# A change to a kernel

A Trainium2 kernel in raw Bass. Each change is traced through the code before it is run; then its result is given, and at the end why.

## The inputs

From the reference program:

~~~python
kernel_name = 'mk_adj_ffn_d1_adj_r2_20ecc3'
~~~

The reference program's inputs, by name, type and shape:

~~~text
x: float32 [128, 128, 128]
adj: float32 [128, 128, 128]
L0_gnn_e_weight: float32 [128, 128]
L0_gnn_Wx: float32 [128, 128]
L0_gnn_Wh: float32 [128, 128]
L0_gnn_b: float32 [128]
L0_ffn_gate_w: float32 [128, 16]
L0_ffn_gate_b: float32 [16]
L0_ffn_w1: float32 [16, 128, 256]
L0_ffn_b1: float32 [16, 256]
L0_ffn_w2: float32 [16, 256, 128]
L0_ffn_b2: float32 [16, 128]
L0_ffn_gamma: float32 [128]
L0_ffn_beta: float32 [128]
~~~

## The kernel

This version passes the check below. Parts that the changes do not touch are left out, as marked.

~~~python
from contextlib import ExitStack
import concourse.bass as bass
from concourse import mybir
F32 = mybir.dt.float32
BF16 = mybir.dt.bfloat16
I32 = mybir.dt.int32
U32 = mybir.dt.uint32
ALU = mybir.AluOpType
ACT = mybir.ActivationFunctionType
AX_X = mybir.AxisListType.X
P = 128
QUAD = 4
NQ = P // QUAD
SLOTS = 8
UN = 4
GNN_EPS = 1e-7
LN_EPS = 1e-5
C_RSTD, C_NMR, C_W1, C_W2, C_TOKEN, C_POS1, C_POS2, C_SPARE = range(P, P + 8)
W_A = P + 8
C_Z, C_Y = P + 8, P + 8 + P
W_B = C_Y + P
NOWHERE = 1 << 20
def build(nc, x, adj, eW, Wx, Wh, b, gate_w, gate_b, w1, b1, w2, b2, gamma, beta, out):
    NE, _, F = w1.shape
    NBLK = P + NE
    NQUAD = NBLK // QUAD
    RING = 6
    NIT = NBLK + 8
    NIN = NBLK + 4
    PAIRS = NE // 2
    REGION = P * P + 2 * P
    TAIL = PAIRS * REGION
    SHIFT = 4096
    ROWS = TAIL + NE * P
    with ExitStack() as ctx:
        def sb(name, shape, dt=F32):
            return ctx.enter_context(nc.sbuf_tensor(name, shape, dt))
        front = ExitStack()
        def fsb(name, shape, dt=F32):
            return front.enter_context(nc.sbuf_tensor(name, shape, dt))
        def sem(name):
            return ctx.enter_context(nc.semaphore(name))
        bank = [ctx.enter_context(nc.psum_tensor(f"bank{i}", [P, 512], F32)) for i in range(8)]
# ... lines 44 to 98 left out
        AX = fsb("AX", [P, P, P])
        HT = fsb("HT", [P, 2, QUAD * P])
# ... lines 101 to 104 left out
        den = fsb("den", [P, QUAD])
        hot = fsb("hot", [P, 2, (QUAD + 1) * 2 * NE], BF16)
        picked = fsb("picked", [P, QUAD * 2, NE])
        x1T = fsb("x1T", [P, 2, QUAD * P])
        bnb = fsb("bnb", [P, SLOTS, QUAD, 6])
        mv = fsb("mv", [P, SLOTS, QUAD, 2])
        nrm = fsb("nrm", [P, SLOTS, QUAD])
        sc = fsb("sc", [P, 5, 2 * QUAD])
        scq = fsb("scq", [P, SLOTS, QUAD])
        bnb2 = fsb("bnb2", [P, 2, QUAD, 6])
        ve2 = fsb("ve2", [P, 2, QUAD])
        lgs = fsb("lgs", [P, 2, QUAD, NE])
        mvs = fsb("mvs", [P, 2, QUAD, 2])
        mx8 = fsb("mx8", [P, 2, QUAD, 8])
        ix8 = fsb("ix8", [P, 2, QUAD, 8], U32)
        s_ld = [sem(f"s_ld{i}") for i in range(SLOTS)]
        s_x2 = [sem(f"s_x2{i}") for i in range(UN)]
        s_w = sem("s_w")
        s_const = sem("s_const")
        s_scq = sem("s_scq")
        s_prep = sem("s_prep")
        s_prepe = sem("s_prepe")
        s_bn = sem("s_bn")
        s_st = sem("s_st")
        s_pc = sem("s_pc")
        s_xs = sem("s_xs")
        s_m1 = sem("s_m1")
        s_ae = sem("s_ae")
        s_rn = sem("s_rn")
        s_th = sem("s_th")
        s_ht = sem("s_ht")
        s_x1 = sem("s_x1")
        s_b2 = sem("s_b2")
        s_v2 = sem("s_v2")
        s_pr = sem("s_pr")
        s_r2 = sem("s_r2")
        s_keep = sem("s_keep")
        s_xt = sem("s_xt")
        s_xe = sem("s_xe")
        s_lg = sem("s_lg")
        s_l1 = sem("s_l1")
        s_l2 = sem("s_l2")
        s_mx = sem("s_mx")
        s_ix = sem("s_ix")
        s_kt = sem("s_kt")
        s_fill = sem("s_fill")
        s_fv = sem("s_fv")
        s_sct = [sem(f"s_sct{i}") for i in range(SLOTS)]
        s_dd, s_ex, s_w1, s_hot, s_nm, s_cnt, s_pos, s_sel, s_red, s_d, s_den, s_chain = (
            sem("s_" + k) for k in ("dd", "ex", "w1", "hot", "nm", "cnt", "pos", "sel", "red", "d", "den", "chain"))
        padded, starts, tables = sem("padded"), sem("starts"), sem("tables")
        padded_b, coded, s_row = sem("padded_b"), sem("coded"), sem("s_row")
        r_w, r_c, r_pool, r_b2, w2_ok = (sem(k) for k in ("r_w", "r_c", "r_pool", "r_b2", "w2_ok"))
        dram_a = nc.dram_tensor("rows_by_first", [ROWS, W_A], F32)
        dram_b = nc.dram_tensor("rows_by_second", [ROWS, W_B], F32)
        x_bt = x.rearrange("b l d -> l b d")
        a_bt = adj.rearrange("b l m -> l b m")
        block = front.enter_context(nc.Block())
        def hold(eng, semaphore, value):
            value = value if isinstance(value, int) else eng.to_reg(value)
            eng.wait_ge(s_const, 1)
            eng.wait_ge(semaphore, value)
        regs = {}
        def numbers(eng, table, most=NE - 1):
            n = regs[id(eng)] = regs.get(id(eng), 0) + 1
            four = [eng.alloc_register(f"expert{n}_{j}") for j in range(QUAD)]
            eng.reg_load(four, table)
            return [bass.RuntimeValue.of_register_unchecked(k).with_bounds(min_val=0, max_val=most) for k in four]
        def pad(eng, e0):
            for e in (e0, e0 + 4):
                for row in numbers(eng, padi[0:1, e:e + 4], ROWS - P):
                    eng.dma_start(dram_a.ap()[bass.ds(row, P), :], filler[:, 0:W_A]).then_inc(padded, 16)
        def pad_b(eng):
            for e in range(0, NE, 4):
                for row in numbers(eng, padi[0:1, NE + e:NE + e + 4], ROWS - P):
                    eng.dma_start(dram_b.ap()[bass.ds(row, P), :], filler[:, :]).then_inc(padded_b, 16)
        limit = {}
        def scatter(dst, idx, src, n):
            return nc.gpsimd.indirect_dma_start(dst, bass.IndirectOffsetOnAxis(ap=idx, axis=0), src, None,
                                                bounds_check=limit[n], oob_is_err=False)
        def beyond(q, n):
            return not (isinstance(q, int) and q < n)
        def quads(eng, body, n=UN):
            for u in range(n):
                body(u, u)
            with eng.Fori(1, NQ // n) as J:
                for u in range(n):
                    body(n * J + u, u)
        @block.sync
        def _(sp):
            for dst, src in ((eW_sb[:, :], eW), (Wx_sb[:, :], Wx), (Wh_sb[:, :], Wh),
                             (gw_sb[:, :], gate_w), (bcol[:, :], b.rearrange("(u o) -> u o", o=1)),
                             (gb_bc[:, :], gate_b.rearrange("(o e) -> o e", o=1).broadcast_to([P, NE]))):
                sp.dma_start(dst, src).then_inc(s_w, 16)
            def batches(q, u):
                if beyond(q, SLOTS):
                    sp.wait_ge(s_m1, q - SLOTS + 1)
                sp.dma_start(xq[:, u, :].rearrange("p (b d) -> p b d", b=QUAD),
                             x_bt[:, bass.ds(QUAD * q, QUAD), :]).then_inc(s_ld[u], 16)
                sp.dma_start(aq[:, u, :].rearrange("p (b d) -> p b d", b=QUAD),
                             a_bt[:, bass.ds(QUAD * q, QUAD), :]).then_inc(s_ld[u], 16)
            def tiles(q, u):
                if beyond(q, UN):
                    sp.wait_ge(s_x1, q - UN + 1)
                sp.dma_start(x2r[:, u, :].rearrange("p (i d) -> p i d", i=QUAD),
                             x[:, bass.ds(QUAD * q, QUAD), :]).then_inc(s_x2[u], 16)
            def filled(dst, w, n):
                return sp.dma_start(dst.rearrange("(i p) w -> p i w", p=P),
                                    filler[:, 0:w].rearrange("p (o w) -> p o w", o=1).broadcast_to([P, n, w]))
            quads(sp, batches, SLOTS)
            for u in range(UN):
                tiles(u, u)
            for k in range(3):
                sp.dma_start(b2k[k * NE:(k + 1) * NE, :], b2).then_inc(r_b2, 16)
            sp.dma_start(W2[:, :, :, :], w2.rearrange("e (c f) h -> f e c h", c=2)).then_inc(r_b2, 16)
            sp.wait_ge(s_fv, 1)
            filled(dram_a.ap()[TAIL:ROWS, :], W_A, NE).then_inc(s_fill, 16)
            for u in range(UN):
                tiles(UN + u, u)
            filled(dram_b.ap()[TAIL:ROWS, :], W_B, NE).then_inc(s_fill, 16)
            sp.dma_start(W1b[:, :, 0:F], w1.rearrange("e h f -> h e f")).then_inc(r_w, 16)
            for c in range(2):
                sp.dma_start(W1b[:, :, F + c], b1.rearrange("e (c f) -> c f e", c=2)[c],
                             allow_slow_non_contiguous=True).then_inc(r_w, 16)
            for dst, src in ((gm_bc, gamma), (bt_bc, beta)):
                sp.dma_start(dst[:, :], src.rearrange("(o e) -> o e", o=1).broadcast_to([P, P])).then_inc(r_w, 16)
            with sp.Fori(2, NQ // UN) as J:
                for u in range(UN):
                    tiles(UN * J + u, u)
            sp.wait_ge(starts, 1)
            pad(sp, 0)
        @block.gpsimd
        def _(pool):
            g = nc.gpsimd
            g.memset(ident[:, :], 0.0).then_inc(s_pc, 1)
            g.memset(mhalf[:, :], -0.5)
            g.memset(eps_ln[:, :], LN_EPS)
            pool.wait_ge(s_pc, 1)
            g.affine_select(out=ident[:, :], in_=ident[:, :], compare_op=ALU.not_equal, fill=1.0, base=0,
                            pattern=[[-1, P]], channel_multiplier=1).then_inc(s_pc, 1)
            pool.wait_ge(s_pc, 2)
            g.tensor_scalar(center[:, :], ident[:, :], -1.0 / P, None, ALU.add).then_inc(s_const, 1)
            g.memset(filler[:, :], 0.0).then_inc(s_pc, 1)
            pool.wait_ge(s_pc, 3)
            g.iota(filler[:, C_TOKEN:C_TOKEN + 1].bitcast(I32), [[0, 1]], base=NOWHERE, channel_multiplier=1)
            g.iota(filler[:, C_POS2:C_POS2 + 1].bitcast(I32), [[0, 1]], base=NOWHERE,
                   channel_multiplier=1).then_inc(s_fv, 1)
            g.memset(st[:, :, :, C_SPARE], 0.0).then_inc(s_row, 1)
            def scale(q, u):
                if u % 2 == 0:
                    return
                n = 3 * ((q + 1) // 2)
                pool.wait_ge(s_st, q + 1)
                g.tensor_tensor(sc[:, 1, :], mv[:, u - 1:u + 1, :, 1].rearrange("p u j -> p (u j)"), eps_ln[:, :], ALU.add)
                g.tensor_scalar(sc[:, 0, :], nrm[:, u - 1:u + 1, :].rearrange("p u j -> p (u j)"), GNN_EPS, None,
                                ALU.max).then_inc(s_pc, 1)
                pool.wait_ge(s_pc, n + 1)
                g.tensor_tensor(sc[:, 2, :], sc[:, 0, :], sc[:, 1, :], ALU.mult).then_inc(s_pc, 1)
                pool.wait_ge(s_pc, n + 2)
                g.tensor_tensor(sc[:, 3, :], sc[:, 0, :], sc[:, 2, :], ALU.mult).then_inc(s_pc, 1)
                pool.wait_ge(s_pc, n + 3)
                if beyond(q, SLOTS):
                    pool.wait_ge(s_xs, q - SLOTS + 1)
                g.tensor_tensor(scq[:, u - 1:u + 1, :].rearrange("p u j -> p (u j)"), sc[:, 3, :], mhalf[:, :],
                                ALU.pow).then_inc(s_scq, 2)
            def rstd(q, u):
                h = u % 2
                pool.wait_ge(s_v2, q + 1)
                g.tensor_tensor(st[:, u, :, C_RSTD], ve2[:, h, :], mhalf[:, 0:QUAD], ALU.pow).then_inc(s_r2, 1)
            def send(q, u):
                hold(pool, s_d, q + 1)
                for j in range(QUAD):
                    scatter(dram_a.ap(), st[:, u, j, C_POS1:C_POS1 + 1].bitcast(I32), st[:, u, j, :],
                            ROWS).then_inc(s_sct[u], 16)
            quads(pool, scale, SLOTS)
            pool.wait_ge(s_row, 1)
            for n in (P * P, ROWS):
                limit[n] = pool.to_reg(n - 1)
            g.memset(ones[:, :], 1.0).then_inc(r_pool, 1)
            g.memset(tri[:, :], 1.0).then_inc(r_pool, 1)
            g.memset(posr[:, :, :, :], 0.0).then_inc(r_pool, 1)
            pool.wait_ge(r_pool, 3)
            g.affine_select(out=tri[:, :], in_=tri[:, :], compare_op=ALU.is_gt, fill=0.0, base=0,
                            pattern=[[1, P]], channel_multiplier=-1)
            g.iota(iota_e[:, :], [[0, 2 * QUAD], [1, NE]], base=0, channel_multiplier=0,
                   allow_small_or_imprecise_dtypes=True)
            ends = posr[:, 1, QUAD, :].rearrange("p (r k o) -> p r k o", r=2, o=2)
            g.iota(ends[:, :, :, 0], [[0, 2], [REGION, PAIRS]], base=0, channel_multiplier=0,
                   allow_small_or_imprecise_dtypes=True)
            g.iota(ends[:, :, :, 1], [[0, 2], [-REGION, PAIRS]], base=1 - REGION, channel_multiplier=0,
                   allow_small_or_imprecise_dtypes=True).then_inc(r_pool, 1)
            g.iota(tok[:, :], [[1, P]], base=0, channel_multiplier=P).then_inc(r_pool, 1)
            pool.wait_ge(r_pool, 5)
            g.tensor_copy(base[:, :], posr[:, 1, QUAD, :]).then_inc(r_c, 1)
            def rest():
                g.iota(iota_b[:, :], [[P, 2]], base=0, channel_multiplier=1,
                       allow_small_or_imprecise_dtypes=True)
                g.memset(et_pe[:, :, :], 0)
                g.memset(et_act[:, :, :], 0)
                g.memset(sel[:, :, :], 0.0).then_inc(r_pool, 1)
                pool.wait_ge(r_pool, 6)
                for k in range(3):
                    g.affine_select(out=sel[:, :, :], in_=sel[:, :, :], compare_op=ALU.not_equal, fill=1.0,
                                    base=-NE * k, pattern=[[-1, NE], [0, P]],
                                    channel_multiplier=1).then_inc(r_pool, 1)
                    pool.wait_ge(r_pool, 7 + k)
            rest()
            def turn(q, u):
                if beyond(q, 1):
                    rstd(q - 1, (u - 1) % SLOTS)
                if beyond(q, 3):
                    send(q - 3, (u - 3) % SLOTS)
            quads(pool, turn, SLOTS)
            rstd(NQ - 1, SLOTS - 1)
            for k in range(3):
                send(NQ - 3 + k, SLOTS - 3 + k)
        @block.tensor
        def _(pe):
            mm = nc.tensor.matmul
            pe.wait_ge(s_w, 16 * 6)
            pe.wait_ge(s_const, 1)
# ... lines 326 to 330 left out
            def agg(q, u):
                pe.wait_ge(s_xs, q + 1)
                if beyond(q, 2):
                    pe.wait_ge(s_ae, q - 1)
                for j in range(QUAD):
                    i = mm(ps_agg[u % 2][:, j * P:(j + 1) * P], xs[:, u % 2, j * P:(j + 1) * P],
                           aq[:, u, j * P:(j + 1) * P], start=True, stop=True)
                i.then_inc(s_m1, 1)
            def turn_h(q, u):
                if beyond(q, 1):
                    pe.wait_ge(s_x1, q)
                for j in range(QUAD):
                    i = nc.tensor.transpose(ps_ht[:, j * P:(j + 1) * P], HT[:, u % 2, j * P:(j + 1) * P], ident[:, :])
                i.then_inc(s_ht, 1)
            def turn_x(q, u):
                pe.wait_ge(s_x1, q + 1)
                if beyond(q, 1):
                    pe.wait_ge(s_xe, q)
                for j in range(QUAD):
                    i = nc.tensor.transpose(ps_xt[:, j * P:(j + 1) * P], st[:, u % SLOTS, j, 0:P],
                                            ident[:, :])
                i.then_inc(s_xt, 1)
            def logits(q, u):
                pe.wait_ge(s_xe, q + 1)
                if beyond(q, 1):
                    pe.wait_ge(s_l1, q)
                for j in range(QUAD):
                    i = mm(ps_lg[:, j * NE:(j + 1) * NE], x1T[:, u % 2, j * P:(j + 1) * P], gwc[:, :],
                           start=True, stop=True)
                i.then_inc(s_lg, 1)
            def count(q, u):
                pe.wait_ge(s_hot, q + 1)
                if beyond(q, 2):
                    pe.wait_ge(s_pos, q - 1)
                o, w = ps_agg[u % 2], 2 * NE
                m = hot[:, u % 2, w:]
                mm(o[:, 0:5 * w], ones[:, :], hot[:, u % 2, :], start=True, stop=False, skip_group_check=True)
                mm(o[:, 0:4 * w], tri[:, :], m, start=False, stop=False, skip_group_check=True)
                for k in range(3, 0, -1):
                    i = mm(o[:, (5 - k) * w:5 * w], ones[:, :], m[:, 0:k * w], start=False, stop=k == 1,
                           skip_group_check=True)
                i.then_inc(s_cnt, 1)
            def fresh(q, u):
                return mm(ps_rnn[u % 2][:, :], Ec[:, :], AX[:, bass.ds(QUAD * q, QUAD), :], start=True, stop=True,
                          skip_group_check=True)
            def steps(q, u):
                for k in range(QUAD):
                    if k or beyond(q, 1):
                        pe.wait_ge(s_th, QUAD * q + k)
                        h = (u if k else u - 1) % 2
                        mm(ps_rnn[u % 2][:, k * P:(k + 1) * P], Wh_sb[:, :],
                           HT[:, h, ((k - 1) % QUAD) * P:((k - 1) % QUAD + 1) * P], start=False, stop=True,
                           skip_group_check=True).then_inc(s_rn, 1)
                    if k == 0 and not (isinstance(q, int) and q == NQ - 1):
                        fresh(q + 1, u + 1)
                    if k == 1 and beyond(q, 1):
                        turn_h(q - 1, u - 1)
                    if k == 2 and beyond(q, 3):
                        count(q - 3, u - 3)
                    if k == 2 and beyond(q, 2):
                        logits(q - 2, u - 2)
                    if k == 3 and beyond(q, 1):
                        turn_x(q - 1, u - 1)
            quads(pe, agg, SLOTS)
            pe.wait_ge(s_ae, NQ)
            fresh(0, 0).then_inc(s_rn, 1)
            for u in range(SLOTS):
                steps(u, u)
            with pe.Fori(1, NQ // SLOTS - 1) as J:
                for u in range(SLOTS):
                    steps(SLOTS * J + u, u)
            for u in range(SLOTS):
                steps(NQ - SLOTS + u, u)
            pe.wait_ge(s_th, P)
            turn_h(NQ - 1, UN - 1)
            count(NQ - 3, UN - 3)
            logits(NQ - 2, UN - 2)
            turn_x(NQ - 1, SLOTS - 1)
            logits(NQ - 1, UN - 1)
            count(NQ - 2, UN - 2)
            count(NQ - 1, UN - 1)
            pe.wait_ge(coded, 1)
            for r in range(2):
# ... lines 414 to 418 left out
        def _(act):
            a = nc.scalar.activation
            act.wait_ge(s_prep, 1)
            nc.scalar.copy(eWcT[:, :], bank[7][:, 0:P]).then_inc(s_prepe, 1)
            act.wait_ge(s_prep, 2)
            nc.scalar.copy(Ec[:, :], bank[7][:, P:2 * P])
            nc.scalar.copy(gwc[:, :], bank[7][:, 2 * P:2 * P + NE]).then_inc(s_prepe, 1)
            def scaled(q, u):
                act.wait_ge(s_scq, q + 1)
                act.wait_ge(s_ld[u], 32 * (q - u) // SLOTS + 32)
                if beyond(q, 2):
                    act.wait_ge(s_m1, q - 1)
                for j in range(QUAD):
                    i = a(xs[:, u % 2, j * P:(j + 1) * P], xq[:, u, j * P:(j + 1) * P], ACT.Identity,
                          scale=scq[:, u, j:j + 1])
                i.then_inc(s_xs, 1)
            def agg_out(q, u):
                act.wait_ge(s_m1, q + 1)
                nc.scalar.copy(AX[:, :, bass.ds(QUAD * q, QUAD)],
                               ps_agg[u % 2][:, :].rearrange("p (b t) -> p t b", b=QUAD)).then_inc(s_ae, 1)
            def first(q, u):
                scaled(q, u)
                if beyond(q, 1):
                    agg_out(q - 1, u - 1)
            def x1T_out(q, u):
                act.wait_ge(s_xt, q + 1)
                if beyond(q, 2):
                    act.wait_ge(s_lg, q - 1)
                nc.scalar.copy(x1T[:, u % 2, :], ps_xt[:, :]).then_inc(s_xe, 1)
            def exps(q, u):
                act.wait_ge(s_dd, q + 1)
                if beyond(q, 2):
                    act.wait_ge(s_w1, q - 1)
                a(ex[:, u % 2, :], dd[:, u % 2, :], ACT.Exp).then_inc(s_ex, 1)
            def steps(q, u):
                for k in range(QUAD):
                    if k == 0 and beyond(q, 2):
                        act.wait_ge(s_ht, q - 1)
                    act.wait_ge(s_rn, QUAD * q + k + 1)
                    a(HT[:, u % 2, k * P:(k + 1) * P], ps_rnn[u % 2][:, k * P:(k + 1) * P], ACT.Tanh,
                      bias=bcol[:, :]).then_inc(s_th, 1)
                    if k == 0 and beyond(q, 2):
                        x1T_out(q - 2, u - 2)
                    if k == 1 and beyond(q, 3):
                        exps(q - 3, u - 3)
            quads(act, first, SLOTS)
            agg_out(NQ - 1, UN - 1)
            quads(act, steps)
            exps(NQ - 3, UN - 3)
            x1T_out(NQ - 2, UN - 2)
            x1T_out(NQ - 1, UN - 1)
            exps(NQ - 2, UN - 2)
            exps(NQ - 1, UN - 1)
            act.wait_ge(starts, 1)
            pad(act, 8)
        @block.vector
        def _(dve):
            v = nc.vector
            def stats(q, u):
                dve.wait_ge(s_ld[u], 32 * (q - u) // SLOTS + 32)
                if beyond(q, SLOTS):
                    dve.wait_ge(s_scq, q - u % 2 - SLOTS + 2)
                for j in range(QUAD):
                    i = v.bn_stats(bnb[:, u, j, :], xq[:, u, j * P:(j + 1) * P])
                i.then_inc(s_bn, 1)
                dve.wait_ge(s_bn, q + 1)
                v.tensor_reduce(nrm[:, u, :], aq[:, u, :].rearrange("p (b d) -> p b d", b=QUAD), AX_X, ALU.add)
                for j in range(QUAD):
                    i = v.bn_aggr(mv[:, u, j, :], bnb[:, u, j, :])
                i.then_inc(s_st, 1)
            def tile_a(q, u):
                dve.wait_ge(s_ht, q + 1)
                dve.wait_ge(s_x2[u % UN], 16 * (q - u % UN) // UN + 16)
                if beyond(q, SLOTS):
                    dve.wait_ge(s_sct[u], 64 * (q - u) // SLOTS)
                v.tensor_tensor(st[:, u, :, 0:P], ps_ht[:, :].rearrange("p (i d) -> p i d", i=QUAD),
                                x2r[:, u % UN, :].rearrange("p (i d) -> p i d", i=QUAD), ALU.add).then_inc(s_x1, 1)
            def tile_b(q, u):
                dve.wait_ge(s_x1, q + 1)
                for j in range(QUAD):
                    i = v.bn_stats(bnb2[:, u % 2, j, :], st[:, u, j, 0:P])
                i.then_inc(s_b2, 1)
            def tile_b2(q, u):
                if beyond(q, 2):
                    hold(dve, s_nm, q - 1)
                hold(dve, s_b2, q + 1)
                for j in range(QUAD):
                    i = v.bn_aggr(mvs[:, u % 2, j, :], bnb2[:, u % 2, j, :])
                i.then_inc(s_pr, 1)
            def tile_b3(q, u):
                dve.wait_ge(s_pr, q + 1)
                if beyond(q, 2):
                    dve.wait_ge(s_r2, q - 1)
                v.tensor_scalar(ve2[:, u % 2, :], mvs[:, u % 2, :, 1], LN_EPS, None, ALU.add).then_inc(s_v2, 1)
            def gate_1(q, u):
                h = u % 2
                dve.wait_ge(s_lg, q + 1)
                dve.wait_ge(s_r2, q + 1)
                v.tensor_tensor(lgs[:, h, :, :], ps_lg[:, 0:QUAD * NE].rearrange("p (i e) -> p i e", i=QUAD),
                                st[:, u, :, C_RSTD:C_RSTD + 1].broadcast_to([P, QUAD, NE]), ALU.mult).then_inc(s_l1, 1)
                v.scalar_tensor_tensor(out=st[:, u, :, C_NMR], in0=mvs[:, h, :, 0], scalar=-1.0,
                                       in1=st[:, u, :, C_RSTD], op0=ALU.mult, op1=ALU.mult).then_inc(s_nm, 1)
            def gate_2(q, u):
                h = u % 2
                dve.wait_ge(s_l1, q + 1)
                v.tensor_tensor(lgs[:, h, :, :], lgs[:, h, :, :],
                                gb_bc[:, :].rearrange("p (o e) -> p o e", o=1).broadcast_to([P, QUAD, NE]),
                                ALU.add).then_inc(s_l2, 1)
            def gate_3(q, u):
                h = u % 2
                if beyond(q, 2):
                    hold(dve, s_hot, q - 1)
                hold(dve, s_l2, q + 1)
                for j in range(QUAD):
                    i = v.max(mx8[:, h, j, :], lgs[:, h, j, :])
                i.then_inc(s_mx, 1)
            def gate_4(q, u):
                h = u % 2
                hold(dve, s_mx, q + 1)
                for j in range(QUAD):
                    i = v.max_index(ix8[:, h, j, :], mx8[:, h, j, :], lgs[:, h, j, :])
                i.then_inc(s_ix, 1)
                if beyond(q, 2):
                    dve.wait_ge(s_ex, q - 1)
                v.tensor_tensor(dd[:, h, :], mx8[:, h, :, 1], mx8[:, h, :, 0], ALU.subtract).then_inc(s_dd, 1)
            def gate_5(q, u):
                h = u % 2
                dve.wait_ge(s_ix, q + 1)
                if beyond(q, 2):
                    dve.wait_ge(s_cnt, q - 1)
                v.tensor_tensor(hot[:, h, 2 * NE:].rearrange("p (j r e) -> p j r e", j=QUAD, r=2),
                                ix8[:, h, :, 0:2].rearrange("p j (r o) -> p j r o", o=1)
                                .broadcast_to([P, QUAD, 2, NE]),
                                iota_e[:, :].rearrange("p (j r e) -> p j r e", j=QUAD, r=2),
                                ALU.is_equal).then_inc(s_hot, 1)
            def soft_1(q, u):
                dve.wait_ge(s_ex, q + 1)
                if beyond(q, 1):
                    dve.wait_ge(s_w1, q)
                v.tensor_scalar(den[:, :], ex[:, u % 2, :], 1.0, None, ALU.add).then_inc(s_den, 1)
            def soft_2(q, u):
                dve.wait_ge(s_den, 2 * q + 1)
                v.reciprocal(st[:, u, :, C_W1], den[:, :]).then_inc(s_den, 1)
            def soft_3(q, u):
                dve.wait_ge(s_den, 2 * q + 2)
                v.tensor_tensor(st[:, u, :, C_W2], st[:, u, :, C_W1], ex[:, u % 2, :], ALU.mult).then_inc(s_w1, 1)
            def place_1(q, u):
                h = u % 2
                dve.wait_ge(s_cnt, q + 1)
                if beyond(q, 1):
                    dve.wait_ge(s_sel, q)
                v.tensor_tensor(posr[:, h, :, :],
                                ps_agg[h][:, 0:(QUAD + 1) * 2 * NE].rearrange("p (j k) -> p j k", j=QUAD + 1),
                                posr[:, 1 - h, QUAD:QUAD + 1, :].broadcast_to([P, QUAD + 1, 2 * NE]),
                                ALU.add).then_inc(s_pos, 1)
            def place_2(q, u):
                h = u % 2
                dve.wait_ge(s_pos, q + 1)
                if beyond(q, 1):
                    dve.wait_ge(s_d, q)
                v.tensor_tensor(picked[:, :, :], posr[:, h, 0:QUAD, :].rearrange("p j (r e) -> p (j r) e", r=2),
                                hot[:, h, 2 * NE:].rearrange("p (k e) -> p k e", e=NE), ALU.mult).then_inc(s_sel, 1)
            def place_3(q, u):
                v.tensor_copy(st[:, u, :, C_TOKEN].bitcast(I32), tok[:, bass.ds(QUAD * q, QUAD)])
                dve.wait_ge(s_sel, q + 1)
                v.tensor_reduce(st[:, u, :, C_POS1:C_POS2 + 1].bitcast(I32),
                                picked[:, :, :].rearrange("p (j r) e -> p j r e", r=2), AX_X, ALU.max,
                                apply_absolute_value=True).then_inc(s_d, 1)
            n = [0]
            def link(i):
                n[0] += 1
                i.then_inc(s_chain, 1)
                dve.wait_ge(s_chain, n[0])
# ... lines 592 to 594 left out
            B = 3 * NE
# ... lines 596 to 610 left out
            def centre_1(q, u):
                if beyond(q, 1):
                    dve.wait_ge(w2_ok, 3 * q)
                v.tensor_reduce(w2m[:, :], w2v[:, bass.ds(q, 1), :], AX_X, ALU.add).then_inc(w2_ok, 1)
            def centre_2(q, u):
                dve.wait_ge(w2_ok, 3 * q + 1)
                v.tensor_scalar(w2m[:, :], w2m[:, :], -1.0 / P, None, ALU.mult).then_inc(w2_ok, 1)
            def centre_3(q, u):
                dve.wait_ge(w2_ok, 3 * q + 2)
                w = w2v[:, bass.ds(q, 1), :].rearrange("p o f -> p (o f)")
                v.tensor_scalar(w, w, w2m[:, :], None, ALU.add).then_inc(w2_ok, 1)
            def turn(q, u):
                order = ((tile_a, 1), (soft_1, 3), (tile_b, 1), (soft_2, 3), (place_1, 3), (tile_b2, 1), (place_2, 3),
                         (soft_3, 3), (tile_b3, 1), (gate_1, 2), (place_3, 3), (gate_2, 2), (gate_3, 2),
                         (centre_1, 0), (gate_4, 2), (centre_2, 0), (gate_5, 2), (centre_3, 0))
                for part, lag in order:
                    if beyond(q, lag) and not (isinstance(q, int) and q - lag >= NQ):
                        part(q - lag, (u - lag) % SLOTS)
            quads(dve, turn, SLOTS)
            for q in range(NQ, NQ + 3):
                turn(q, q % SLOTS)
            dve.wait_ge(s_d, NQ)
            final = posr[:, (NQ - 1) % 2, QUAD, :]
            pads = padi[:, :].rearrange("p (k o) -> p k o", o=2)
            ends = final[0:1, :].rearrange("p (k o) -> p k o", o=2)
            v.tensor_copy(pads[:, :, 0], ends[:, :, 0])
            v.tensor_scalar(pads[:, :, 1], ends[:, :, 1], -1.0, float(1 - P), ALU.mult, ALU.add).then_inc(starts, 1)
            link(v.memset(zeros[:, :], 0.0))
            link(v.memset(stride[:, :, :, :], float(SHIFT)))
            link(v.tensor_tensor(cnt[:, :], final, base[:, :], ALU.subtract))
            link(v.tensor_scalar(cnti[:, :], cnt[:, :], float(P - 1), None, ALU.add))
            link(v.tensor_scalar(nbi[:, :], cnti[:, :], 7, None, ALU.arith_shift_right))
            link(v.tensor_copy(nb[:, :, :].rearrange("p r e -> p (r e)"), nbi[:, :]))
            for r in range(2):
                link(v.tensor_tensor_scan(iend[:, r, :], nb[:, r, :], zeros[:, :], 0.0, ALU.add, ALU.add))
            halves = nb[:, :, :].rearrange("p r (k o) -> p r k o", o=2)
            link(v.tensor_tensor(stride[:, :, :, 0], halves[:, :, :, 0], halves[:, :, :, 1], ALU.add))
            link(v.tensor_scalar(stride[:, :, :, 0], stride[:, :, :, 0], -1.0, float(REGION // P + SHIFT), ALU.mult,
                                 ALU.add))
            every = [P, 2, 2, NE]
            link(v.tensor_tensor(past[:, :, :, :],
                                 iota_b[:, :].rearrange("p (r c e) -> p r c e", r=1, e=1).broadcast_to(every),
                                 iend[:, :, :].rearrange("p r (c e) -> p r c e", c=1).broadcast_to(every), ALU.is_ge))
            link(v.tensor_tensor(past[:, :, :, :], past[:, :, :, :],
                                 stride[:, :, :, :].rearrange("p r (c k) o -> p r c (k o)", c=1).broadcast_to(every), ALU.mult))
            link(v.tensor_reduce(code[:, :, :], past[:, :, :, :], AX_X, ALU.add))
            v.tensor_tensor(code[:, :, :], code[:, :, :],
                            iota_b[:, :].rearrange("p (r c) -> p r c", r=1).broadcast_to([P, 2, 2]),
                            ALU.add).then_inc(coded, 1)
            dve.wait_ge(coded, 2)
            link(v.tensor_copy(vi[:, :, :], bank[7][0:1, :].rearrange("p (r i) -> p r i", r=2)[:, :, 0:NIN]))
            link(v.tensor_scalar(ei[:, :, :], vi[:, :, :], SHIFT.bit_length() - 1, None, ALU.arith_shift_right))
            v.tensor_scalar(si[:, :, :], vi[:, :, :], SHIFT - 1, None, ALU.bitwise_and)
            v.tensor_scalar(et_act[:, :, 0:NIN], ei[:, :, :], NE - 1, None, ALU.min)
            link(v.tensor_scalar(et_pe[:, :, 2:NIN + 2], ei[:, :, :], NE - 1, None, ALU.min))
            v.tensor_scalar(sti[:, :, :], si[:, :, :], float(P), None, ALU.mult).then_inc(tables, 1)
        front.close()
        R = sb("R", [P, RING, QUAD, W_B])
        xT = sb("xT", [P, 2, QUAD * P])
        wr = sb("wr", [P, 2, QUAD, F + 2])
        hs = sb("hs", [P, 2, 2, 2 * P])
        fsc = sb("fsc", [P, 2, QUAD])
        fst = sb("fst", [P, QUAD, 6])
        fmv = sb("fmv", [P, QUAD, 2])
        fve = sb("fve", [P, QUAD])
        fsd = sb("fsd", [P, QUAD])
        frs = sb("frs", [P, QUAD])
        e_beta = sem("e_beta")
        e_ld = [sem(f"e_ld{i}") for i in range(RING)]
        e_sc = [sem(f"e_sc{i}") for i in range(RING)]
        e_z, e_zt, e_xe, e_wc, e_h, e_r0, e_r1, e_o, e_acc, e_bn, e_ag, e_ve, e_sd, e_f1, e_f2, e_fin, e_rs = (
            sem("e_" + k) for k in ("z", "zt", "xe", "wc", "h", "r0", "r1", "o", "acc", "bn", "ag", "ve", "sd", "f1",
                                    "f2", "fin", "rs"))
        out_rows = out.rearrange("b l d -> (b l) d")
        ps_z, ps_h, ps_o = bank[0], (bank[1:3], bank[3:5]), bank[5:7]
        scrap = sb("scrap", [P, 1])
        def loads_of(r, G, u):
            return 64 * (G - u) // RING + 64
        with nc.Block() as block:
            def passes(eng, body):
                for r in range(2):
                    n = NQUAD // RING
                    for u in range(RING):
                        body(r, u, u + NQUAD * r, u, False)
                    with eng.Fori(1, n - 1) as J:
                        for u in range(RING):
                            body(r, RING * J + u, RING * J + u + NQUAD * r, u, False)
                    for u in range(RING):
                        q = NQUAD - RING + u
                        body(r, q, q + NQUAD * r, u, u == RING - 1)
            @block.sync
            def _(sp):
                def quad(r, q, G, u, last):
                    if not (isinstance(G, int) and G < RING):
                        sp.wait_ge(e_sc[u], 64 * (G - u) // RING)
                    rows = numbers(sp, sti[0:1, r, bass.ds(QUAD * q, QUAD)], ROWS - P)
                    for j, row in enumerate(rows):
                        if r == 0:
                            sp.dma_start(R[:, u, j, 0:W_A], dram_a.ap()[bass.ds(row, P), :]).then_inc(e_ld[u], 16)
                        else:
                            sp.dma_start(R[:, u, j, :], dram_b.ap()[bass.ds(row, P), :]).then_inc(e_ld[u], 16)
                sp.wait_ge(tables, 1)
                for u in range(SLOTS):
                    sp.wait_ge(s_sct[u], 64 * NQ // SLOTS)
                sp.wait_ge(s_fill, 32)
                sp.wait_ge(padded, 16 * NE)
                for r in range(2):
                    if r == 0:
                        for u in range(RING):
                            quad(r, u, u, u, False)
                        pad_b(sp)
                    else:
                        sp.wait_ge(padded_b, 16 * NE)
                        for u in range(RING):
                            sp.wait_ge(e_sc[u], 64 * NQUAD // RING)
                    with sp.Fori(1 - r, NQUAD // RING) as J:
                        for u in range(RING):
                            quad(r, RING * J + u, RING * J + u + NQUAD * r, u, False)
                for u in range(RING):
                    sp.wait_ge(e_sc[u], 64 * 2 * NQUAD // RING)
            @block.gpsimd
            def _(pool):
                g = nc.gpsimd
                def quad(r, q, G, u, last):
                    for j in range(QUAD):
                        if r == 0:
                            if j == 0:
                                hold(pool, e_beta, G + 1)
                            if j % 2 == 0:
                                hold(pool, e_acc, 2 * G + j // 2 + 1)
                            scatter(dram_b.ap(), R[:, u, j, C_POS2:C_POS2 + 1].bitcast(I32), R[:, u, j, :],
                                    ROWS).then_inc(e_sc[u], 16)
                        else:
                            if j == 0:
                                hold(pool, e_fin, G - NQUAD + 1)
                            scatter(out_rows, R[:, u, j, C_TOKEN:C_TOKEN + 1].bitcast(I32), R[:, u, j, C_Y:W_B],
                                    P * P).then_inc(e_sc[u], 16)
                passes(pool, quad)
            @block.tensor
            def _(pe):
                mm = nc.tensor.matmul
                pe.wait_ge(r_w, 16 * 5)
                pe.wait_ge(r_pool, 9)
                pe.wait_ge(w2_ok, 3 * NQ)
                pe.wait_ge(tables, 1)
                def turn(r, G, u):
                    if r:
                        pe.wait_ge(e_ld[u], loads_of(r, G, u))
                    else:
                        pe.wait_ge(e_z, G + 1)
                    if not (isinstance(G, int) and G < 1):
                        pe.wait_ge(e_xe, G)
                    for j in range(QUAD):
                        i = nc.tensor.transpose(ps_z[:, j * P:(j + 1) * P], R[:, u, j, C_Z:C_Y],
                                                ident[:, :])
                    i.then_inc(e_zt, 1)
                def first(G, u, h):
                    if h == 0:
                        pe.wait_ge(e_xe, G + 1)
                    pe.wait_ge(e_wc, 2 * G + h + 1)
                    for c in range(2):
                        for j in range(2 * h, 2 * h + 2):
                            i = mm(ps_h[c][h][:, (j % 2) * P:(j % 2 + 1) * P], wr[:, u % 2, j, c * P:(c + 1) * P],
                                   xT[:, u % 2, j * P:(j + 1) * P], start=True, stop=True)
                    i.then_inc(e_h, 1)
                def second(r, G, h, e):
                    n = 2 * G + h
                    if not (isinstance(G, int) and G < 1):
                        pe.wait_ge(e_acc, n - 1)
                    if not r:
                        pe.wait_ge(e_r0, n + 1)
                    pe.wait_ge(e_r1, n + 1)
                    for k in range(2):
                        o = ps_o[h][:, k * P:(k + 1) * P]
                        mm(o, sel[:, bass.ds(e[k], 1), :].rearrange("p o m -> p (o m)"), b2s[:, :], start=True,
                           stop=False, skip_group_check=True)
                        for c in range(2):
                            i = mm(o, hs[:, h, c, k * P:(k + 1) * P],
                                   W2[:, bass.ds(e[k], 1), c, :].rearrange("p o f -> p (o f)"), start=False,
                                   stop=c == 1, skip_group_check=True)
                    i.then_inc(e_o, 1)
                def experts(r, q):
                    return numbers(pe, et_pe[0:1, r, bass.ds(QUAD * q, QUAD)])
                def quad(r, q, G, u, last):
                    start = isinstance(q, int) and q == 0
                    if start:
                        turn(r, G, u)
                    first(G, u, 0)
                    e = experts(r, q)
                    if not start:
                        second(r, G - 1, 1, e[0:2])
                    first(G, u, 1)
                    if not last:
                        turn(r, G + 1, (u + 1) % RING)
                    second(r, G, 0, e[2:4])
                    if last:
                        second(r, G, 1, experts(r, q + 1))
                passes(pe, quad)
            @block.scalar
            def _(act):
                a = nc.scalar.activation
                act.wait_ge(tables, 1)
                act.wait_ge(r_w, 16 * 5)
                def turn_out(G, u):
                    act.wait_ge(e_zt, G + 1)
                    nc.scalar.copy(xT[:, u % 2, :], ps_z[:, :]).then_inc(e_xe, 1)
                def weights(r, q, G, u, j, e):
                    if j == 0 and not (isinstance(G, int) and G < 2):
                        act.wait_ge(e_h, 2 * G - 2)
                        if r == 0 or (isinstance(q, int) and q < 2):
                            act.wait_ge(e_r0, 2 * G - 2)
                        act.wait_ge(e_r1, 2 * G - 2)
                    i = nc.scalar.copy(wr[:, u % 2, j, :], W1b[:, bass.ds(e, 1), :].rearrange("p o f -> p (o f)"))
                    if j % 2:
                        i.then_inc(e_wc, 1)
                def relu(r, G, u, h):
                    n = 2 * G + h
                    act.wait_ge(e_h, n + 1)
                    if not (isinstance(G, int) and G < 1):
                        act.wait_ge(e_o, n - 1)
                    for c in range(2) if r else range(1, 2):
                        for k in range(2):
                            i = a(hs[:, h, c, k * P:(k + 1) * P], ps_h[c][h][:, k * P:(k + 1) * P], ACT.Relu,
                                  bias=wr[:, u % 2, 2 * h + k, F + c:F + c + 1])
                    i.then_inc(e_r1, 1)
                def root(G):
                    n = G - NQUAD
                    act.wait_ge(e_ve, n + 1)
                    if not (isinstance(n, int) and n < 1):
                        act.wait_ge(e_rs, n)
                    a(fsd[:, :], fve[:, :], ACT.Sqrt).then_inc(e_sd, 1)
                def experts(r, q):
                    return numbers(act, et_act[0:1, r, bass.ds(QUAD * q, QUAD)])
                def quad(r, q, G, u, last):
                    start = isinstance(q, int) and q == 0
                    if start:
                        for j, e in enumerate(experts(r, q)):
                            weights(r, q, G, u, j, e)
                        turn_out(G, u)
                    e = None if last else experts(r, q + 1)
                    v = (u + 1) % RING
                    relu(r, G, u, 0)
                    if not last:
                        weights(r, q + 1, G + 1, v, 0, e[0])
                        weights(r, q + 1, G + 1, v, 1, e[1])
                    relu(r, G, u, 1)
                    if not last:
                        turn_out(G + 1, v)
                        weights(r, q + 1, G + 1, v, 2, e[2])
                        weights(r, q + 1, G + 1, v, 3, e[3])
                    if r == 1 and not start:
                        root(G - 1)
                    if last and r == 1:
                        root(G)
                passes(act, quad)
            @block.vector
            def _(dve):
                v = nc.vector
                dve.wait_ge(r_w, 16 * 5)
                def zed(r, G, u):
                    dve.wait_ge(e_ld[u], loads_of(r, G, u))
                    for j in range(QUAD):
                        i = v.tensor_scalar(R[:, u, j, C_Z:C_Y], R[:, u, j, 0:P],
                                            R[:, u, j, C_RSTD:C_RSTD + 1], R[:, u, j, C_NMR:C_NMR + 1],
                                            ALU.mult, ALU.add)
                    i.then_inc(e_z, 1)
                def relu(G, u, h):
                    n = 2 * G + h
                    dve.wait_ge(e_h, n + 1)
                    if not (isinstance(G, int) and G < 1):
                        dve.wait_ge(e_o, n - 1)
                    for k in range(2):
                        i = v.tensor_scalar(hs[:, h, 0, k * P:(k + 1) * P], ps_h[0][h][:, k * P:(k + 1) * P],
                                            wr[:, u % 2, 2 * h + k, F:F + 1], 0.0, ALU.add, ALU.max)
                    i.then_inc(e_r0, 1)
                def share(r, G, u, h):
                    dve.wait_ge(e_o, 2 * G + h + 1)
                    w = C_W2 if r else C_W1
                    for k in range(2):
                        j = 2 * h + k
                        y = R[:, u, j, C_Y:W_B]
                        i = v.scalar_tensor_tensor(out=y, in0=ps_o[h][:, k * P:(k + 1) * P],
                                                   scalar=R[:, u, j, w:w + 1],
                                                   in1=y if r else R[:, u, j, C_Z:C_Y], op0=ALU.mult,
                                                   op1=ALU.add)
                    i.then_inc(e_acc, 1)
                def norm_a(G, u):
                    m = G - NQUAD
                    hold(dve, e_acc, 2 * G + 2)
                    for j in range(QUAD):
                        i = v.bn_stats(fst[:, j, :], R[:, u, j, C_Y:W_B])
                    i.then_inc(e_bn, 1)
                    hold(dve, e_bn, m + 1)
                    v.memset(scrap[:, :], 0.0)
                    for j in range(QUAD):
# ... lines 906 to 909 left out
                def norm_b(G, u):
                    m = G - NQUAD
                    y = R[:, u, :, C_Y:W_B]
                    v.tensor_tensor(y, y, gm_bc[:, :].rearrange("p (o d) -> p o d", o=1).broadcast_to([P, QUAD, P]),
# ... lines 914 to 923 left out
                def add_beta(G, u):
                    dve.wait_ge(e_z, G + 1)
                    x1 = R[:, u, :, 0:P]
                    v.tensor_tensor(x1, x1, bt_bc[:, :].rearrange("p (o d) -> p o d", o=1).broadcast_to([P, QUAD, P]),
                                    ALU.add).then_inc(e_beta, 1)
                def quad(r, q, G, u, last):
                    start = isinstance(q, int) and q == 0
                    before = (u - 1) % RING
                    if start and r == 0:
                        zed(r, G, u)
                    if not last and r == 0:
                        zed(r, G + 1, (u + 1) % RING)
                    if not r:
                        relu(G, u, 0)
                    if not start:
                        share(r, G - 1, before, 1)
                        if r:
                            norm_a(G - 1, before)
                    if not r:
                        relu(G, u, 1)
                        add_beta(G, u)
                    share(r, G, u, 0)
                    if r and not start:
                        norm_b(G - 1, before)
                    if last:
                        share(r, G, u, 1)
                        if r:
                            norm_a(G, u)
                            norm_b(G, u)
                passes(dve, quad)
_INS = ['x', 'adj', 'L0_gnn_e_weight', 'L0_gnn_Wx', 'L0_gnn_Wh', 'L0_gnn_b', 'L0_ffn_gate_w', 'L0_ffn_gate_b',
        'L0_ffn_w1', 'L0_ffn_b1', 'L0_ffn_w2', 'L0_ffn_b2', 'L0_ffn_gamma', 'L0_ffn_beta']
def kernel(**inputs):
# ... lines 957 to 962 left out
    for name in _INS:
        a = _np.ascontiguousarray(inputs[name])
        arrays[f"in_{name}_dram"] = a
        args.append(nc.dram_tensor(f"in_{name}_dram", a.shape, _mybir.dt.from_np(a.dtype), kind="ExternalInput").ap())
    args.append(nc.dram_tensor("out_0_dram", inputs['x'].shape, F32, kind="ExternalOutput").ap())
# ... lines 968 to 971 left out
~~~

## The check

Each version is built for the chip and then run in the instruction-level simulator with its race detector on. The run must end, and the outputs must be finite and agree with the reference within bounds. A version can fail by a data race, a semaphore race, a deadlock, NaN or inf, wrong values, a read of memory that it has not written, or a refusal by the build. The simulator fills memory that was never written with NaN and refuses most reads of bytes that still belong to an earlier tile.

## Change 1, to the kernel above

~~~diff
--- before.py
+++ after.py
@@ -149,7 +149,7 @@
         s_kt = sem("s_kt")
         s_fill = sem("s_fill")
         s_fv = sem("s_fv")
-        s_sct = [sem(f"s_sct{i}") for i in range(SLOTS)]
+        s_sct = [sem("s_sct_even"), sem("s_sct_odd")]
         s_dd, s_ex, s_w1, s_hot, s_nm, s_cnt, s_pos, s_sel, s_red, s_d, s_den, s_chain = (
             sem("s_" + k) for k in ("dd", "ex", "w1", "hot", "nm", "cnt", "pos", "sel", "red", "d", "den", "chain"))
         padded, starts, tables = sem("padded"), sem("starts"), sem("tables")
@@ -182,6 +182,9 @@
         def scatter(dst, idx, src, n):
             return nc.gpsimd.indirect_dma_start(dst, bass.IndirectOffsetOnAxis(ap=idx, axis=0), src, None,
                                                 bounds_check=limit[n], oob_is_err=False)
+        def few(n, j, landed):
+            if j >= 2 or not (isinstance(n, int) and n < 1):
+                hold(nc.gpsimd, landed[j % 2], 32 * n + 16 * (j // 2))
         def beyond(q, n):
             return not (isinstance(q, int) and q < n)
         def quads(eng, body, n=UN):
@@ -274,8 +277,9 @@
             def send(q, u):
                 hold(pool, s_d, q + 1)
                 for j in range(QUAD):
+                    few(q, j, s_sct)
                     scatter(dram_a.ap(), st[:, u, j, C_POS1:C_POS1 + 1].bitcast(I32), st[:, u, j, :],
-                            ROWS).then_inc(s_sct[u], 16)
+                            ROWS).then_inc(s_sct[j % 2], 16)
             quads(pool, scale, SLOTS)
             pool.wait_ge(s_row, 1)
             for n in (P * P, ROWS):
@@ -490,7 +494,8 @@
                 dve.wait_ge(s_ht, q + 1)
                 dve.wait_ge(s_x2[u % UN], 16 * (q - u % UN) // UN + 16)
                 if beyond(q, SLOTS):
-                    dve.wait_ge(s_sct[u], 64 * (q - u) // SLOTS)
+                    for sent in s_sct:
+                        dve.wait_ge(sent, 32 * (q - SLOTS + 1))
                 v.tensor_tensor(st[:, u, :, 0:P], ps_ht[:, :].rearrange("p (i d) -> p i d", i=QUAD),
                                 x2r[:, u % UN, :].rearrange("p (i d) -> p i d", i=QUAD), ALU.add).then_inc(s_x1, 1)
             def tile_b(q, u):
@@ -677,7 +682,7 @@
         frs = sb("frs", [P, QUAD])
         e_beta = sem("e_beta")
         e_ld = [sem(f"e_ld{i}") for i in range(RING)]
-        e_sc = [sem(f"e_sc{i}") for i in range(RING)]
+        e_sc = [sem("e_sc_even"), sem("e_sc_odd")]
         e_z, e_zt, e_xe, e_wc, e_h, e_r0, e_r1, e_o, e_acc, e_bn, e_ag, e_ve, e_sd, e_f1, e_f2, e_fin, e_rs = (
             sem("e_" + k) for k in ("z", "zt", "xe", "wc", "h", "r0", "r1", "o", "acc", "bn", "ag", "ve", "sd", "f1",
                                     "f2", "fin", "rs"))
@@ -702,7 +707,8 @@
             def _(sp):
                 def quad(r, q, G, u, last):
                     if not (isinstance(G, int) and G < RING):
-                        sp.wait_ge(e_sc[u], 64 * (G - u) // RING)
+                        for sent in e_sc:
+                            sp.wait_ge(sent, 32 * (G - RING + 1))
                     rows = numbers(sp, sti[0:1, r, bass.ds(QUAD * q, QUAD)], ROWS - P)
                     for j, row in enumerate(rows):
                         if r == 0:
@@ -710,8 +716,8 @@
                         else:
                             sp.dma_start(R[:, u, j, :], dram_b.ap()[bass.ds(row, P), :]).then_inc(e_ld[u], 16)
                 sp.wait_ge(tables, 1)
-                for u in range(SLOTS):
-                    sp.wait_ge(s_sct[u], 64 * NQ // SLOTS)
+                for sent in s_sct:
+                    sp.wait_ge(sent, 32 * NQ)
                 sp.wait_ge(s_fill, 32)
                 sp.wait_ge(padded, 16 * NE)
                 for r in range(2):
@@ -721,13 +727,13 @@
                         pad_b(sp)
                     else:
                         sp.wait_ge(padded_b, 16 * NE)
-                        for u in range(RING):
-                            sp.wait_ge(e_sc[u], 64 * NQUAD // RING)
+                        for sent in e_sc:
+                            sp.wait_ge(sent, 32 * NQUAD)
                     with sp.Fori(1 - r, NQUAD // RING) as J:
                         for u in range(RING):
                             quad(r, RING * J + u, RING * J + u + NQUAD * r, u, False)
-                for u in range(RING):
-                    sp.wait_ge(e_sc[u], 64 * 2 * NQUAD // RING)
+                for sent in e_sc:
+                    sp.wait_ge(sent, 32 * 2 * NQUAD)
             @block.gpsimd
             def _(pool):
                 g = nc.gpsimd
@@ -738,13 +744,15 @@
                                 hold(pool, e_beta, G + 1)
                             if j % 2 == 0:
                                 hold(pool, e_acc, 2 * G + j // 2 + 1)
+                            few(G, j, e_sc)
                             scatter(dram_b.ap(), R[:, u, j, C_POS2:C_POS2 + 1].bitcast(I32), R[:, u, j, :],
-                                    ROWS).then_inc(e_sc[u], 16)
+                                    ROWS).then_inc(e_sc[j % 2], 16)
                         else:
                             if j == 0:
                                 hold(pool, e_fin, G - NQUAD + 1)
+                            few(G, j, e_sc)
                             scatter(out_rows, R[:, u, j, C_TOKEN:C_TOKEN + 1].bitcast(I32), R[:, u, j, C_Y:W_B],
-                                    P * P).then_inc(e_sc[u], 16)
+                                    P * P).then_inc(e_sc[j % 2], 16)
                 passes(pool, quad)
             @block.tensor
             def _(pe):
~~~

### Trace

1. Hunks in order.
 - `s_sct` shrinks from 8 semaphores to 2, even and odd.
 - New helper `few(n, j, landed)` issues a `hold` on `nc.gpsimd`.
 - `send` calls `few` before each scatter to `dram_a` and increments `s_sct[j % 2]`.
 - `tile_a` (VectorE) waits on both `s_sct` for `32 * (q - SLOTS + 1)` before it rewrites an `st` slot.
 - `e_sc` shrinks from 6 to 2.
 - Phase-2 `sp` `quad` waits on both `e_sc` for `32 * (G - RING + 1)` before it reloads an `R` slot.
 - The entry wait on `s_sct` becomes `32 * NQ`, the wait between passes `32 * NQUAD`, and the final wait `32 * 2 * NQUAD`.
 - Phase-2 pool `quad` calls `few(G, j, e_sc)` in both passes and increments `e_sc[j % 2]`.
 No buffer, bank or shape changes.

2. Sizes. `pad(sp, 0)` and `pad(act, 8)` issue 8 DMAs each, and `padded` is awaited at `16 * NE`, so NE = 16. Then NBLK = 144, NQUAD = 36, NQ = 32. The ring has 6 slots and `st` has 8.

3. Can one shared semaphore mix the completions of two scatters in flight? The Trainium skill's DMA page warns that a threshold can be met early when DMAs in flight share a semaphore, because each DMA contributes sixteen separate increments. Scatter (n, j) is preceded on semaphore `j % 2` by 2n + j//2 scatters, worth 32n + 16(j//2). `few` waits for exactly that value.
 - n=0: j=0 and j=1 have no wait and use different semaphores. j=2 waits even >= 16 and j=3 waits odd >= 16.
 - n=1: j=0 waits even >= 32, j=1 odd >= 32, j=2 even >= 48, j=3 odd >= 48.
 - n=31: j=3 waits odd >= 1008 and ends at 1024.
 So each semaphore has at most one DMA outstanding. A value 16k can be reached only when its first k scatters have fully landed. The line `hold(nc.gpsimd, landed[j % 2], 32 * n + 16 * (j // 2))` closes the question.

4. Does the looped form of `send` keep the same count? Static turns u=3..7 send quads 0..4. With J=1, u=0, q-3 = 5 and `few` waits 160, where five quads have given 5·32 = 160. The last loop turn, q=31, sends 28; the tail sends 29, 30 and 31. For 29 the wait is 928 = 29·32. The guard `not (isinstance(n, int) and n < 1)` is true for a runtime value, so none is skipped. The counts agree.

5. Is the `st` slot still released properly? `tile_a(q)` writes slot q mod 8, which scatter quad q-8 reads. It waits for both semaphores at 32(q-7), meaning quads 0..q-8 are complete. For q=8 the value is 32, the end of quad 0. For q=20 it is 416, quads 0..12. For q=31 it is 768, quads 0..23, and slot 7 was last sent as quad 23. At J=1, u=0 the call has q=7 as a runtime value and waits for 0, which is harmless because slot 7 has no earlier user. The old wait there, `64 * (q - u) // SLOTS`, was also 0. Waiting on both covers even and odd j, so no reader is left uncovered. Later writers `rstd`, `gate_1`, `soft_2`, `soft_3` and `place_3` follow `tile_a(q)` through `s_v2` or on VectorE behind it.

6. Can the new waits form a cycle in phase 1? `tile_a(q)` needs `send(q-8)`, which pool issues in turn q-5, after `rstd(q-6)`. `rstd(q-6)` needs `tile_b3(q-6)`, in VectorE turn q-5, before `tile_a(q)` in turn q+1. `send(q-8)` also needs `place_3(q-8)`, also in turn q-5. The added `few` waits concern scatters already issued earlier by pool, and those DMAs depend on no engine to finish. Pool is delayed and not blocked.

7. Phase-2 slot reuse. SP loads G into slot G mod 6 after both `e_sc` reach 32(G-5), so quads 0..G-6 are done. G=6 waits 32, the end of quad 0. G=20 waits 480. G=35 waits 960, quads 0..29, and slot 5 was last used by 29. In pass two G starts at 36 and waits 992, already covered by the gate of 1152 = 32·36. G=71 waits 2112 = 66·32, quads 0..65, and slot 5's last user is 65. All hold.

8. Does `few` in `passes` count across the passes? In pass two the first G is the int 36, so `few(36, 0)` waits 1152, which is exactly pass one's total per semaphore. Then 1153..1168 belongs to j=0, and j=2 waits 1168. The last, G=71 j=3, waits 2288 and ends at 2304 = `32 * 2 * NQUAD`. The count never resets and no constant disagrees.

9. Are DRAM reads behind the writes? Each `s_sct` is awaited at 1024 = 32·32, covering all 128 scatters. Before pass two reads `dram_b`, both `e_sc` reach 1152, 72 scatters each, all 144. The end waits 2304 on each, all 288. `padded`, `padded_b` and `s_fill` are untouched.

10. Could SP and pool block each other in phase 2? SP's load of G needs scatters through G-6. These need `e_beta` and `e_acc` of G-6 or, in pass two, `e_fin` of G-6. In pass one VectorE in quad G-6 looks ahead to `zed` G-5, and PE's `turn` looks ahead to G-5. Even finishing quad G-6's second half needs loads only through G-4, which SP issues earlier. `share(G-6, 1)` lies in quad G-5, whose look-ahead reaches G-4, also earlier than G. The slack survives.

11. Is each name and operand legal? `hold`, `limit` and `e_sc` are defined before they are called; `few` runs only inside the blocks. `s_const` lives in `ctx` and pool already uses `hold` in phase 2. Pool gains 4 `to_reg` values per runtime quad: 32 in phase 1 and 24 per phase-2 loop. SP's `numbers` already allocates well over 64 registers over its bodies (96 with its pads), so distinct names alone are not the limit. The skill does not state a register count; 2304 exceeds the former 768, a residual risk. Semaphore use falls by 10.

12. Stale index: every printed use of `s_sct[u]` or `e_sc[u]` is replaced. `kernel`, `norm_a` and `norm_b` are partly left out and nothing is assumed of their hidden lines.

13. Weighing. Thresholds, reuse distances and totals match, and progress has no new cycle. The riskiest new access is `tile_a` overwriting an `st` slot on the strength of a shared count. The per-parity serialising wait in `few`, together with `32 * (q - SLOTS + 1)` on both semaphores, closes it. The remaining doubt is builder limits on registers or semaphore values. The forecast is a pass.

Verdict before the run: it passes the check (chance of passing: 88 in 100).

### Result

The version passed the check. It also gave the right result on a Trainium2 chip.

## Why change 1 passed

A near version failed with a semaphore race:

~~~text
SemaphoreRace: Pool (I-503) waits for semaphore $142 s_sct0 >= 16, which can be met by Pool (I-499) (incremented it to 16) and also by Pool (I-500) (incremented it to 32): on hardware the wait may pass after either.
~~~

From that version to this one (the hunks that bear on the fault; 3 others are left out):

~~~diff
--- before.py
+++ after.py
@@ -150,5 +150,5 @@
         s_fill = sem("s_fill")
         s_fv = sem("s_fv")
-        s_sct = [sem(f"s_sct{i}") for i in range(SLOTS)]
+        s_sct = [sem("s_sct_even"), sem("s_sct_odd")]
         s_dd, s_ex, s_w1, s_hot, s_nm, s_cnt, s_pos, s_sel, s_red, s_d, s_den, s_chain = (
             sem("s_" + k) for k in ("dd", "ex", "w1", "hot", "nm", "cnt", "pos", "sel", "red", "d", "den", "chain"))
@@ -183,9 +183,7 @@
             return nc.gpsimd.indirect_dma_start(dst, bass.IndirectOffsetOnAxis(ap=idx, axis=0), src, None,
                                                 bounds_check=limit[n], oob_is_err=False)
-        def few(n, u, j, slots, landed):
-            if j >= 2:
-                hold(nc.gpsimd, landed[u], 64 * (n - u) // slots + 16 * (j - 1))
-            elif not (isinstance(n, int) and n < 1):
-                hold(nc.gpsimd, landed[(u - 1) % slots], 64 * (n - 1 - (u - 1) % slots) // slots + 16 * (j + 3))
+        def few(n, j, landed):
+            if j >= 2 or not (isinstance(n, int) and n < 1):
+                hold(nc.gpsimd, landed[j % 2], 32 * n + 16 * (j // 2))
         def beyond(q, n):
             return not (isinstance(q, int) and q < n)
@@ -280,7 +278,7 @@
                 hold(pool, s_d, q + 1)
                 for j in range(QUAD):
-                    few(q, u, j, SLOTS, s_sct)
+                    few(q, j, s_sct)
                     scatter(dram_a.ap(), st[:, u, j, C_POS1:C_POS1 + 1].bitcast(I32), st[:, u, j, :],
-                            ROWS).then_inc(s_sct[u], 16)
+                            ROWS).then_inc(s_sct[j % 2], 16)
             quads(pool, scale, SLOTS)
             pool.wait_ge(s_row, 1)
@@ -497,5 +495,6 @@
                 dve.wait_ge(s_x2[u % UN], 16 * (q - u % UN) // UN + 16)
                 if beyond(q, SLOTS):
-                    dve.wait_ge(s_sct[u], 64 * (q - u) // SLOTS)
+                    for sent in s_sct:
+                        dve.wait_ge(sent, 32 * (q - SLOTS + 1))
                 v.tensor_tensor(st[:, u, :, 0:P], ps_ht[:, :].rearrange("p (i d) -> p i d", i=QUAD),
                                 x2r[:, u % UN, :].rearrange("p (i d) -> p i d", i=QUAD), ALU.add).then_inc(s_x1, 1)
@@ -684,5 +683,5 @@
         e_beta = sem("e_beta")
         e_ld = [sem(f"e_ld{i}") for i in range(RING)]
-        e_sc = [sem(f"e_sc{i}") for i in range(RING)]
+        e_sc = [sem("e_sc_even"), sem("e_sc_odd")]
         e_z, e_zt, e_xe, e_wc, e_h, e_r0, e_r1, e_o, e_acc, e_bn, e_ag, e_ve, e_sd, e_f1, e_f2, e_fin, e_rs = (
             sem("e_" + k) for k in ("z", "zt", "xe", "wc", "h", "r0", "r1", "o", "acc", "bn", "ag", "ve", "sd", "f1",
@@ -745,13 +745,13 @@
                             if j % 2 == 0:
                                 hold(pool, e_acc, 2 * G + j // 2 + 1)
-                            few(G, u, j, RING, e_sc)
+                            few(G, j, e_sc)
                             scatter(dram_b.ap(), R[:, u, j, C_POS2:C_POS2 + 1].bitcast(I32), R[:, u, j, :],
-                                    ROWS).then_inc(e_sc[u], 16)
+                                    ROWS).then_inc(e_sc[j % 2], 16)
                         else:
                             if j == 0:
                                 hold(pool, e_fin, G - NQUAD + 1)
-                            few(G, u, j, RING, e_sc)
+                            few(G, j, e_sc)
                             scatter(out_rows, R[:, u, j, C_TOKEN:C_TOKEN + 1].bitcast(I32), R[:, u, j, C_Y:W_B],
-                                    P * P).then_inc(e_sc[u], 16)
+                                    P * P).then_inc(e_sc[j % 2], 16)
                 passes(pool, quad)
             @block.tensor
~~~

The likeliest break is the count in `few`. Two scatters may be in flight with nothing to order their increments, and a wait that counts only one of them must not be reachable by the other's increments. In this version scatter (n, j) increments only `s_sct[j % 2]`. Before it is issued, Pool runs `hold(nc.gpsimd, landed[j % 2], 32 * n + 16 * (j // 2))`, the full total of every earlier scatter on that semaphore. Each semaphore therefore has at most one scatter outstanding, and the two in flight use different semaphores.

The near version let j=0 and j=1 of a quad both increment `s_sct[u]`. At j=2 it then held on `landed[u]` for `64 * (n - u) // slots + 16 * (j - 1)`, which is 16 for quad 0. The message says exactly this: `s_sct0 >= 16` can be met by I-499 or by I-500. That these are the j=0 and j=1 scatters is likely; the message gives only their ids and the values 16 and 32.

The rule comes from the message. The Trainium skill's DMA page supports it for the chip: two DMAs in flight on one semaphore can satisfy a threshold before the earlier has landed.

`tile_a` matches the new count by waiting on both semaphores for `32 * (q - SLOTS + 1)`, the total through quad q-8, the slot's last reader. `e_sc` follows the same scheme.

The trace in hindsight. Step 3 decided it: it counted what precedes each scatter on its own semaphore and found at most one outstanding. Recounted: 28 to 31 sent last in phase 1, 1024 per `s_sct`, 1152 per `e_sc` after pass one, 2304 at the end, 768 as the former largest `e_sc` wait, 96 SP registers. Step 11 left register and semaphore-value limits open; the pass, in the simulator and on the chip, settles both for this kernel. Step 10 argued progress with the lines of `norm_a` and `norm_b` partly left out; the completed runs settle that no hang occurs there.

To carry over. When a change limits how many DMAs are in flight by waiting on their completion semaphores, check for each intermediate wait that every increment it does not count is ordered after the wait or after the increments it counts. Then recompute every slot-reuse and final wait for the new number of semaphores.
